# A change to a kernel

A Trainium2 kernel in Tile. Each change is traced through the code before it is run; then its result is given, and at the end why.

## The inputs

From the reference program:

~~~python
kernel_name = 'mk_xattn_ffn_d4_seqx_r8_94c0ba'
~~~

The reference program's inputs, by name, type and shape:

~~~text
x: float32 [32, 64, 128]
ctx_1024: float32 [32, 64, 128]
L0_xattn_ln1_g: float32 [128]
L0_xattn_ln1_b: float32 [128]
L0_xattn_ln2_g: float32 [128]
L0_xattn_ln2_b: float32 [128]
L0_xattn_Wq: float32 [128, 1024]
L0_xattn_Wkv: float32 [128, 2048]
L0_xattn_Wo: float32 [1024, 128]
L0_ffn_ln_gamma: float32 [128]
L0_ffn_ln_beta: float32 [128]
L0_ffn_fc1_q: int32 [128, 512]
L0_ffn_fc1_scales: float32 [1, 512]
L0_ffn_fc1_bias: float32 [512]
L0_ffn_fc2_q: int32 [512, 128]
L0_ffn_fc2_scales: float32 [4, 128]
L0_ffn_fc2_bias: float32 [128]
L1_xattn_Wq: float32 [128, 128]
L1_xattn_bq: float32 [128]
L1_xattn_Wk: float32 [128, 128]
L1_xattn_bk: float32 [128]
L1_xattn_Wv: float32 [128, 128]
L1_xattn_bv: float32 [128]
L1_xattn_Wo: float32 [128, 128]
L1_xattn_bo: float32 [128]
L1_ffn_w_r1: float32 [128, 32]
L1_ffn_b_r1: float32 [32]
L1_ffn_w_r2: float32 [32, 8]
L1_ffn_b_r2: float32 [8]
L1_ffn_w_h1: float32 [128, 32]
L1_ffn_b_h1: float32 [32]
L1_ffn_w_h2: float32 [32, 1]
L1_ffn_b_h2: float32 [1]
L1_ffn_expert_w1: float32 [8, 256, 64]
L1_ffn_expert_b1: float32 [8, 64]
L1_ffn_expert_w2: float32 [8, 64, 384]
L1_ffn_expert_b2: float32 [8, 384]
L1_ffn_w_s1: float32 [256, 64]
L1_ffn_b_s1: float32 [64]
L1_ffn_w_s2: float32 [64, 384]
L1_ffn_b_s2: float32 [384]
L1_ffn_shared_weight: float32 []
L1_ffn_w_f1: float32 [128, 256]
L1_ffn_b_f1: float32 [256]
L1_ffn_w_f2: float32 [256, 128]
L1_ffn_b_f2: float32 [128]
L1_ffn_integration_weight: float32 [128]
L1_ffn_mu: float32 [128]
L2_xattn_Wq: float32 [128, 128]
L2_xattn_bq: float32 [128]
L2_xattn_Wk: float32 [128, 128]
L2_xattn_bk: float32 [128]
L2_xattn_Wv: float32 [128, 128]
L2_xattn_bv: float32 [128]
L2_xattn_Wo: float32 [128, 128]
L2_xattn_bo: float32 [128]
L2_ffn_W_in: float32 [128, 512]
L2_ffn_b_in: float32 [512]
L2_ffn_W_out: float32 [512, 128]
L2_ffn_b_out: float32 [128]
L3_xattn_Wq: float32 [128, 128]
L3_xattn_bq: float32 [128]
L3_xattn_Wk: float32 [128, 128]
L3_xattn_bk: float32 [128]
L3_xattn_Wv: float32 [128, 128]
L3_xattn_bv: float32 [128]
L3_xattn_Wo: float32 [128, 128]
L3_xattn_bo: float32 [128]
L3_ffn_gate_w: float32 [8, 128]
L3_ffn_weight: float32 [8, 128, 128]
~~~

## The kernel

This version passes the check below. Parts that the changes do not touch are left out, as marked.

~~~python
import math
from contextlib import ExitStack, nullcontext
from types import SimpleNamespace
import numpy as np
import concourse.bass as bass
import concourse.tile as tile
from concourse import bass_isa, mybir
from concourse._compat import with_exitstack
from concourse.masks import make_identity
F32 = mybir.dt.float32
F32R = mybir.dt.float32r
BF16 = mybir.dt.bfloat16
# ... lines 13 to 17 left out
P = 128
NT = 16
NG = 4
GT = 4
GN = GT * P
UT = 2
UN = UT * P
S = 64
# ... lines 26 to 46 left out
def col(K, name, i=0):
    at = COL_AT[name] + i
    return K.cols[:, at : at + 1]
BANKS = {"s": 2, "t": 2, "c1": 1, "c2": 1, "g": 1, "n": 1}
def bank(K, tag, shape, dt=F32):
    if tag == "c":
        K.cturn = not K.cturn
        tag = "c2" if K.cturn else "c1"
    if tag == "1":
        tag = "c1"
    if tag == "2":
        tag = "c2"
    return K.ps.tile(shape, dt, tag=tag, name=f"{tag}_ps", bufs=BANKS[tag])
class Task:
    def __init__(self, steps):
        self.steps = steps
    def step(self):
        return next(self.steps, StopIteration) is not StopIteration
    def finish(self):
        while self.step():
            pass
def interleave(K, units, depth=2, lag=1, rate=1):
# ... lines 69 to 84 left out
class Later:
    def __init__(self, K):
        self.__dict__.update(K=K, nc=self, vector=self)
    def __setattr__(self, name, value):
        setattr(self.K, name, value)
    def __getattr__(self, name):
        K = self.__dict__["K"]
        if hasattr(K, name):
            return getattr(K, name)
        if not hasattr(K.nc.vector, name) or name in ENGINES:
            return getattr(K.nc, name)
        def call(*args, **kwargs):
            step = getattr(K.nc.vector, name)(*args, **kwargs)
            in_turn(K, [K.mark, step])
            return step
        return call
ENGINES = ("vector", "scalar", "gpsimd", "tensor", "sync")
def ln_moments(K, pool, xg, own=""):
# ... lines 103 to 105 left out
    mv = pool.tile([P, n, 2], F32, name=f"ln_mv{own}")
# ... lines 107 to 110 left out
def rsqrt(K, pool, v, name):
    out = pool.tile(list(v.shape), F32, name=name)
    K.nc.gpsimd.tensor_tensor(out, v, K.neghalf.to_broadcast(list(v.shape)), ALU.pow)
    return out
def ln_stats(K, pool, xg, own=""):
    mv = ln_moments(K, pool, xg, own)
    rs = pool.tile([P, xg.shape[1]], F32, name="ln_rs")
    K.nc.vector.tensor_scalar(rs, mv[:, :, 1], EPS, None, ALU.add)
    return mv, rsqrt(K, pool, rs, f"ln_rstd{own}")
# ... lines 120 to 123 left out
def ln_apply(K, out, xg, mv, rstd, after=None):
    for t in range(xg.shape[1]):
        step = K.nc.vector.tensor_scalar(
            out[:, t, :], xg[:, t, :], mv[:, t, 0:1], rstd[:, t : t + 1], ALU.subtract, ALU.mult
        )
        if after:
            in_turn(K, [after, step])
    return step
def normed(K, pool, xg, name, tag="", stats=None, after=None):
    mv, rstd = stats or ln_stats(K, pool, xg)
    xn = pool.tile(list(xg.shape), F32, name=name, tag=tag or name)
    K.normed = ln_apply(K, xn, xg, mv, rstd, after)
    return xn
def turned(K, src, tag, dt=F32):
    n = src.shape[1]
    ps = bank(K, tag, [P, n, P], dt)
    for t in range(n):
        K.nc.tensor.transpose(ps[:, t, :], src[:, t, :], K.identr if dt == F32R else K.ident)
    return ps.rearrange("p t k -> p (t k)")
def split(K, pool, src, name, engine=None, bufs=None, after=None):
# ... lines 144 to 150 stand in the diff
        K.mark = first
    K.split_end = (engine or nc.gpsimd).tensor_tensor(lo, src, hi.bitcast(F32), ALU.subtract)
    return hi, lo
def load_split(K, pool, name, shape, src, tmp, tag, after=None, minus=None):
    raw = tmp.tile(shape, F32, name=f"{name}_raw", tag=tag)
    for part, place in src(raw) if callable(src) else ((raw, src),):
        K.nc.sync.dma_start(part, place)
    if minus is not None:
        K.nc.scalar.mul(raw[:, minus, :], raw[:, minus, :], -1.0)
    return split(K, pool, raw, name, after=after)
def mm3(K, ps, w, x, start, stop):
    for i, (a, b) in enumerate(((0, 0), (1, 0), (0, 1))):
        step = K.nc.tensor.matmul(ps, w[a], x[b], start=start and i == 0, stop=stop and i == 2)
# ... lines 164 to 166 left out
def bias_row(K, pool, terms, name, tag="n"):
    nc = K.nc
    ps = bank(K, tag, [P, P])
    for i, (vec, mat) in enumerate(terms):
        nc.tensor.matmul(
            ps, vec.to_broadcast([P, P]), mat, start=(i == 0), stop=(i == len(terms) - 1)
# ... lines 173 to 176 left out
def top2(K, pool, lg, below, name):
# ... lines 178 to 181 left out
    for i in range(2):
# ... lines 183 to 185 left out
        nc.vector.tensor_tensor(s, lg, m.unsqueeze(2).to_broadcast(full), ALU.is_equal)
        nc.vector.tensor_tensor(s, s, K.rank.unsqueeze(1).to_broadcast(full), ALU.mult)
# ... lines 188 to 190 left out
        nc.vector.tensor_tensor(hot, s, ms.unsqueeze(2).to_broadcast(full), ALU.is_equal)
# ... lines 192 to 195 left out
        hots.append(hot)
        tops.append(m)
    return hots, tops
def constants(K, pool):
    nc = K.nc
    K.ident = pool.tile([P, P], F32, name="ident")
    make_identity(nc, K.ident)
    K.identb = pool.tile([P, P], BF16, name="identb")
    nc.vector.tensor_copy(K.identb, K.ident)
    K.pair_mask = pool.tile([P, GT, P], BF16, name="pair_mask")
# ... lines 206 to 208 left out
    K.neghalf = pool.tile([P, 1], F32, name="neghalf")
    nc.vector.memset(K.neghalf, -0.5)
def later_constants(K, pool):
    nc = K.nc
    K.identr = pool.tile([P, P], F32R, name="identr")
    nc.vector.tensor_copy(K.identr, K.ident)
    K.half = pool.tile([P, NCOL], F32, name="half_cols")
    in_turn(K, [K.lat0, nc.vector.tensor_scalar(K.half, K.cols, 0.5, None, ALU.mult)])
    K.rank = pool.tile([P, 8], F32, name="rank")
    for e in range(8):
        nc.vector.memset(K.rank[:, e : e + 1], float(8 - e))
# ... lines 220 to 223 left out
def l0_products(K, out, left, right, hf, tags=("s", "t"), after=None):
    ps = [bank(K, tag, [P, 4, P]) for tag in tags]
    for j in range(4):
        for r in range(2):
            rows = slice(r * S, (r + 1) * S)
            step = K.nc.tensor.matmul(ps[r][:, j, :], left[rows, 4 * hf + j, :], right[rows, 4 * hf + j, :], start=True, stop=True)
            if after is not None:
# ... lines 231 to 236 stand in the diff
        tc.tile_pool(name="l0x_w", bufs=1, reuse_waits="tile") as wp,
        tc.tile_pool(name="l0x_g", bufs=2, reuse_waits="tile") as gp,
        tc.tile_pool(name="l0x_t", bufs=L0_BUFS, reuse_waits="tile") as tp,
    ):
        C = SimpleNamespace(gp=gp, tp=tp, tok={}, keys={}, G={})
        C.A = tuple(wp.tile([P, 16, P], F32R, name=f"A_{n}") for n in ("hi", "lo"))
        C.N = wp.tile([P, 16, P], F32, name="N")
        with tc.tile_pool(name="first", bufs=1, side="right", reuse_waits="tile") as first:
            l0_load(K, C, 0)
            keep_warm(K, bank(K, "1", [P, 512]), WARM_START)
            w = {n: first.tile([P, 8, P], F32, name=n) for n in ("WqT", "WkT", "WvT", "Wo")}
            from_dram = {n: ins[f"L0_xattn_{n}"].rearrange("(c p) d -> p c d", p=P) for n in w}
            half = [slice(4 * hf, 4 * hf + 4) for hf in range(2)]
            gains = wp.tile([P, 2, P], F32, name="gains")
            K.kv_gamma, K.kv_beta = gains[:, 0, :], gains[:, 1, :]
            for hf in range(2):
                nc.sync.dma_start(w["WqT"][:, half[hf], :], from_dram["WqT"][:, half[hf], :])
                nc.scalar.dma_start(w["WkT"][:, half[hf], :], from_dram["WkT"][:, half[hf], :])
                if hf == 0:
                    nc.sync.dma_start(gains, ins["gains"])
            l0_load(K, C, 1)
            K.cols = K.load(K.const, "cols", [P, NCOL], ins["cols"])
            nc.sync.dma_start(w["WvT"], from_dram["WvT"])
            nc.scalar.dma_start(w["Wo"], from_dram["Wo"])
            heads = lambda t, hf, r: t.rearrange("p (c r) d -> p r c d", r=2)[:, r, half[hf], :]
            def take_A(ps, hf, r):
                hi, lo = (heads(a, hf, r) for a in C.A)
                scale = 1.0 / math.sqrt(64.0)
                nc.scalar.activation(hi, ps, AF.Copy, scale=scale)
# ... lines 266 to 272 stand in the diff
            with tc.issue_after(K.projected.ins):
                for hf in range(2):
                    l0_products(K, lambda ps, hf, r: nc.scalar.copy(heads(C.N, hf, r), ps), w["WvT"], w["Wo"], hf, N_TAGS)
        mid_begin(K)
        units = [(q, t, hf, b) for q in range(8) for t in range(2) for hf in range(2) for b in range(2)]
        interleave(K, (Task(l0_unit(K, C, *u)) for u in units), L0_DEPTH, L0_LAG, L0_RATE)
def l0_load(K, C, q):
# ... lines 280 to 288 stand in the diff
    with K.tc.issue_after(K.lat0.ins) if q == 1 else nullcontext():
        mv = ln_moments(K, gp, tok)
# ... lines 291 to 293 left out
    ln_apply(K, tok, tok, mv, rsqrt(K, gp, rs, "ln_rstd"))
    full = [P, GT, P]
    engine = nc.vector if q == 0 else nc.gpsimd
    engine.tensor_tensor(tok, tok, K.kv_gamma.unsqueeze(1).to_broadcast(full), ALU.mult)
    engine.tensor_tensor(tok, tok, K.kv_beta.unsqueeze(1).to_broadcast(full), ALU.add)
    kvT = gp.tile(full, F32, name="kvT", bufs=3)
# ... lines 300 to 305 stand in the diff
        K.turn0, K.lat0 = turn, K.split_end
    tokp = split(K, gp, tok, "tokp", bufs=3)
    C.keys[q] = (kvT, latp, tokp)
def l0_project(K, C, q, n, tag="g"):
    nc = K.nc
    if n == 0:
        C.G[q] = C.gp.tile([P, 4, 16, S], F32, name="G")
    ps = bank(K, tag, [P, 2, 4, S])
    for i in range(2):
        step = mm3(K, ps[:, i, :, :], both(C.A, lambda a: a[:, 2 * n + i, :]), C.keys[q][1], True, True)
    if n == 3:
        K.projected = step
    nc.scalar.copy(C.G[q][:, :, 2 * n : 2 * n + 2, :], ps.rearrange("p h b s -> p b h s"))
def l0_unit(K, C, q, t, hf, b):
    nc, tp = K.nc, C.tp
    n = 4 * t + 2 * hf + b
# ... lines 322 to 324 left out
    if n == 0 and q + 2 < 8:
        l0_load(K, C, q + 2)
        if q == 0:
            for g in range(NG):
                x = K.x[g] = K.const.tile([P, GT, P], F32, name=f"x{g}")
                in_turn(K, [K.tok_step, K.nc.sync.dma_start(x, K.tokens(K.ins["x"], g))])
    if n == 2 and q + 2 < 8:
        l0_inputs(K, C, q + 2)
    if (hf, b) == (0, 0):
        C.Ct = C.gp.tile([P, 16, P], F32, name="Ct", bufs=1)
    Ct = C.Ct
    ps = bank(K, "s", [P, 4, P])
    for j in range(4):
        h = 8 * hf + 2 * j
        nc.tensor.matmul(ps[:, j, :], G[:, bb, h : h + 2, :].rearrange("p h s -> p (h s)"), kvT[:, bb, :], start=True, stop=True)
    nm = tp.tile([P, 4], F32, name="nm")
    K.mark = nc.vector.tensor_reduce(nm, ps, AX.X, ALU.max, negate=True)
    e = tp.tile([P, 4, P], F32, name="e")
    rs = tp.tile([P, 4], F32, name="rs")
    if n % L0_EVERY:
        nc.vector.tensor_tensor(e, ps, nm.unsqueeze(2).to_broadcast([P, 4, P]), ALU.add)
# ... lines 346 to 354 left out
    nc.gpsimd.tensor_tensor(e, e, rs.unsqueeze(2).to_broadcast([P, 4, P]), ALU.mult)
    yield
    ps = bank(K, "t", [P, 4, P])
    for j in range(4):
        nc.tensor.transpose(ps[:, j, :], e[:, j, :], K.ident)
    hi = tp.tile([P, 4, P], F32R, name="pT_hi", bufs=2)
    lo = tp.tile([P, 4, P], F32R, name="pT_lo", bufs=2)
    nc.scalar.copy(hi, ps)
    nc.vector.tensor_tensor(lo, ps, hi.bitcast(F32), ALU.subtract)
    yield
    ps = bank(K, "1", [P, 8, S])
    mm3(K, ps.rearrange("p h s -> p (h s)"), both(tokp, lambda x: x[:, bb, :]), both((hi, lo), lambda x: x.rearrange("p j k -> p (j k)")), True, True)
    nc.scalar.copy(Ct[:, 8 * hf : 8 * hf + 8, b * S : (b + 1) * S], ps)
    if (hf, b) == (1, 1):
        x = K.x[q // 2][:, (q % 2) * 2 + t, :]
        ps = bank(K, "g", [P, P])
        for h in range(16):
            nc.tensor.matmul(ps, Ct[:, h, :], C.N[:, h, :], start=(h == 0), stop=(h == 15))
        nc.vector.tensor_tensor(x, ps, x, ALU.add)
# ... lines 374 to 391 stand in the diff
    q = K.load(gp, "b", [P, 4, P], K.ins["L0_ffn_fc2_q"].rearrange("(c p) d -> p c d", p=P), I32)
    s = K.load(gp, "c", [P, 4, P], K.ins["L0_ffn_fc2_scales"].partition_broadcast(P))
    K.w2 = wp.tile([P, 4, P], F32, name="w2")
    nc.vector.tensor_scalar(K.w2, q, -128.0, 0.25, ALU.add, ALU.mult)
    nc.gpsimd.tensor_tensor(K.w2, K.w2, s, ALU.mult)
    K.b2 = bias_row(K, wp, [(col(K, "L0_ffn_fc2_bias"), K.ident)], "b2")
    nc.vector.tensor_scalar(K.b2, K.b2, 0.5, None, ALU.mult)
    yield
    all3 = gp.tile([P, 3, P], F32, name="w3", tag="d")
    w = {n: all3[:, i, :] for i, n in enumerate(("Wq", "Wk", "Wv"))}
    for n, t in w.items():
        nc.sync.dma_start(t, K.ins[f"L1_xattn_{n}"])
    K.Wo1 = K.load(wp, "Wo1", [P, P], K.ins["L1_xattn_Wo"])
    scale = 1.0 / math.sqrt(128.0)
    K.A1 = wp.tile([P, P], F32, name="A1")
    K.c1 = wp.tile([P, 1], F32, name="c1")
    ps = bank(K, "n", [P, 3, P])
    nc.tensor.matmul(ps[:, 0, :], w["Wq"], w["Wk"], start=True, stop=True)
    nc.tensor.matmul(ps[:, 1, :], w["Wv"], K.Wo1, start=True, stop=True)
    nc.tensor.matmul(ps[:, 2, 0:1], w["Wk"], col(K, "L1_xattn_bq"), start=True, stop=True)
    nc.vector.tensor_scalar(K.A1, ps[:, 0, :], scale, None, ALU.mult)
    K.N1 = wp.tile([P, P], F32, name="N1")
    nc.vector.tensor_copy(K.N1, ps[:, 1, :])
    nc.vector.tensor_scalar(K.c1, ps[:, 2, 0:1], scale, None, ALU.mult)
# ... lines 416 to 422 stand in the diff
    full = [P, GT, P]
    def tile(tag, shape=full, dt=F32, bufs=None):
        return gp.tile(shape, dt, tag=tag, name=tag, bufs=bufs)
    ctx = tile("ctx")
    nc.sync.dma_start(ctx, K.tokens(K.ins["ctx_1024"], g))
    ps = turned(K, ctx, "n")
    K.ctxT[g] = K.const.tile([P, GN], F32, name=f"ctxT{g}")
    nc.scalar.copy(K.ctxT[g], ps)
# ... lines 431 to 435 left out
    ps = turned(K, h, "n")
    hT = tile("b", [P, GN])
    hi, lo = tile("c", [P, GN], F32R), tile("d", [P, GN], F32R)
    nc.scalar.activation(hi, ps, AF.Identity, bias=col(K, "L0_ffn_ln_beta"), scale=col(K, "L0_ffn_ln_gamma"))
# ... lines 440 to 446 left out
    nc.gpsimd.tensor_tensor(xn, xn, K.b2.unsqueeze(1).to_broadcast(full), ALU.add)
# ... lines 448 to 450 left out
        ps = bank(K, W1_TAGS[c % len(W1_TAGS)], [P, GN])
# ... lines 452 to 454 left out
        nc.scalar.activation(th, ps, AF.Tanh, bias=half_col(K, "L0_ffn_fc1_bias", c), scale=half_col(K, "L0_ffn_fc1_scales", c))
# ... lines 456 to 458 left out
    ps = bank(K, "n", full)
# ... lines 460 to 465 left out
    ps = turned(K, qn, "n")
# ... lines 467 to 469 left out
    ps = bank(K, "n", [P, GN])
    nc.tensor.matmul(ps, K.A1, qT, start=True, stop=True)
    G = tile("c", [P, GN])
    nc.scalar.activation(G, ps, AF.Identity, bias=K.c1)
    nc.gpsimd.tensor_tensor(xg, xg, K.bo1.unsqueeze(1).to_broadcast(full), ALU.add)
    yield
    ps = bank(K, "n", full)
# ... lines 477 to 480 left out
    ps = bank(K, "n", full)
    nc.tensor.matmul(ps, K.identb, K.pair_mask, start=True, stop=False)
# ... lines 483 to 486 left out
    nc.vector.tensor_reduce(nm, ps, AX.X, ALU.max, negate=True)
# ... lines 488 to 493 left out
    ps = turned(K, e, "n")
# ... lines 495 to 497 left out
    ps = bank(K, "n", [P, GN])
# ... lines 499 to 504 left out
    ps = bank(K, "n", full)
# ... lines 506 to 511 left out
    K.beside.append(Task(l1_ffn_router(K, gp, g)))
def l1_ffn_weights(K, pool, tmp):
    nc, ins = K.nc, K.ins
    K.rt = tmp.tile([P, GT, P], F32R, name="rt")
    nc.gpsimd.memset(K.rt.bitcast(F32), 0.0)
    nc.gpsimd.tensor_copy(K.rt, K.rt.bitcast(F32))
    K.w_r1 = K.load(K.moe_r, "w_r1", [P, 32], ins["L1_ffn_w_r1"])
    K.w_r2 = K.load(K.moe_r, "w_r2", [P, 32], ins["L1_ffn_w_r2"])
    K.w_h2 = K.load(pool, "w_h2", [P, 4], ins["L1_ffn_w_h2"])
    K.w_h1 = pool.tile([P, P], F32, name="w_h1")
    for i in range(4):
        nc.sync.dma_start(K.w_h1[:, 32 * i : 32 * i + 32], ins["L1_ffn_w_h1"])
    K.sw = pool.tile([P, 1], F32, name="sw")
    nc.scalar.activation(K.sw, half_col(K, "L1_ffn_shared_weight"), AF.Tanh)
    nc.vector.tensor_scalar(K.sw, K.sw, 0.5, 0.5, ALU.mult, ALU.add)
    K.rw = pool.tile([P, 1], F32, name="rw")
    nc.vector.tensor_scalar(K.rw, K.sw, -0.5, 0.5, ALU.mult, ALU.add)
    at = COL_AT["L1_ffn_b_r2"]
    K.br2 = bias_row(K, K.moe_r, [(K.cols[:, at : at + 1], K.ident)], "br2")
    yield
    K.w1p = load_split(K, K.moe_1, "w1e", [P, 2, 512], K.chunks(ins["L1_ffn_expert_w1"]), tmp, "y", minus=1)
    yield
    halves = [slice(r * S, (r + 1) * S) for r in range(2)]
    K.ws1p = load_split(
        K, K.moe_1, "ws1", [P, 2, P], lambda raw: [(raw[:, :, half], K.chunks(ins["L1_ffn_w_s1"])) for half in halves],
        tmp, "b", minus=1,
    )
    K.ws2p = load_split(K, pool, "ws2", [P, 384], lambda raw: [(raw[half, :], ins["L1_ffn_w_s2"]) for half in halves], tmp, "c")
    at = COL_AT["L1_ffn_b_s1"]
    K.bs1 = pool.tile([P, 1], F32, name="bs1")
    for half in halves:
        nc.sync.dma_start(K.bs1[half, :], ins["cols"][0:S, at : at + 1])
    K.wf1 = K.load(pool, "wf1", [P, 256], ins["L1_ffn_w_f1"])
    yield
    hi = K.b2p = pool.tile([P, 2, 384], F32R, name="b2r_hi")
    nc.gpsimd.memset(hi.bitcast(F32), 0.0)
    nc.scalar.copy(hi, hi.bitcast(F32))
# ... lines 549 to 555 stand in the diff
    nc.scalar.copy(K.selp, K.selp.bitcast(F32))
    sel = ins["sel"].rearrange("p (c n) -> p c n", n=P)
    for i, tag in enumerate(("b", "c")):
        chunks = slice(i * 3, (i + 1) * 3)
# ... lines 560 to 567 stand in the diff
    raw = K.load(tmp, "d", [P, 2, P], K.chunks(ins["L1_ffn_w_f2"]))
    K.wf2 = pool.tile([P, 2, P], F32, name="wf2")
    nc.gpsimd.tensor_tensor(K.wf2, raw, row.unsqueeze(1).to_broadcast([P, 2, P]), ALU.mult)
    yield
    K.bf2 = pool.tile([P, 1], F32, name="bf2")
    nc.vector.tensor_tensor(K.bf2, col(K, "L1_ffn_b_f2"), half_col(K, "L1_ffn_integration_weight"), ALU.mult)
    K.w2p = load_split(K, K.moe_2, "w2e", [P, 4, 384], K.chunks(ins["L1_ffn_expert_w2"]), tmp, "y")
# ... lines 575 to 578 left out
HSPLIT = lambda nc: nc.scalar.copy
# ... lines 580 to 598 left out
def half_col(K, name, i=0):
    at = COL_AT[name] + i
    return K.half[:, at : at + 1]
def l1_ffn(K, ctx):
    nc, tc = K.nc, K.tc
    with ExitStack() as stack:
        mp = [stack.enter_context(tc.tile_pool(name=f"l1f_m{i}", bufs=1, reuse_waits="tile")) for i in range(MASK_BUFS)]
        C = SimpleNamespace(mp=mp)
        units = [Task(l1_ffn_unit(K, C, g, u)) for g in range(NG) for u in range(GT // UT)]
        tail = K.behind.pop()
        while K.behind:
            K.behind.pop(0).finish()
        for unit in units[:MASK_BUFS]:
            unit.step()
        behind = [Task(l1_ffn_behind(K, ctx, tail))]
        with (
            tc.tile_pool(name="l1f_p", bufs=G_BUFS, reuse_waits="tile") as C.pp,
            tc.tile_pool(name="l1f_g", bufs=2, reuse_waits="tile") as C.gp,
            tc.tile_pool(name="l1f_t", bufs=T_BUFS, reuse_waits="tile") as C.ep,
            tc.tile_pool(name="l1f_hh", bufs=1, reuse_waits="tile") as C.hh,
            tc.tile_pool(name="l1f_mh", bufs=MH_BUFS, reuse_waits="tile") as C.mh,
            tc.tile_pool(name="l1f_h", bufs=2, reuse_waits="tile") as C.h,
            tc.tile_pool(name="l1f_ml", bufs=MH_BUFS, reuse_waits="tile") as C.ml,
# ... lines 622 to 641 left out
    K.turned0 = queries(K, tp, 0, 0, ("ctx_hi", "ctx_lo"))
# ... lines 643 to 651 left out
    ps = turned(K, xn, tag)
# ... lines 653 to 655 left out
    K.xT[g] = xT
    ps = bank(K, tag, [P, P])
# ... lines 658 to 660 left out
    nc.scalar.activation(hr, ps, AF.Gelu, bias=col(K, "L1_ffn_b_r1"))
    yield
    ps = bank(K, tag, full)
    nc.tensor.matmul(ps, hr, K.w_r2, start=True, stop=True)
# ... lines 665 to 676 left out
        hi = rt[:, :, 64 * k + 8]
# ... lines 678 to 680 left out
    ps = turned(K, rt, tag, F32R)
    rT = K.route.tile([P, GN], F32R, name=f"rT{g}")
    nc.vector.tensor_copy(rT, ps)
    K.rT[g] = rT
def l1_ffn_unit(K, C, g, u):
    nc = K.nc
    tags = EARLY_TAGS if g * (GT // UT) + u < MASK_BUFS else LATE_TAGS
    turn = iter(range(5))
    tok = slice(u * UN, (u + 1) * UN)
    xT = K.xT[g][:, tok]
    rT = K.rT[g][:, tok]
    slot = MASK_BUFS - 1 - (g * (GT // UT) + u) % MASK_BUFS
# ... lines 693 to 695 left out
        ps = bank(K, tags[next(turn) % len(tags)], [P, 2, UN])
# ... lines 697 to 699 left out
    ps = bank(K, tags[next(turn) % len(tags)], [P, 2, UN])
# ... lines 701 to 704 left out
    gp, ep = C.gp, C.ep
# ... lines 706 to 708 left out
    for it in range(2):
# ... lines 710 to 728 left out
        ps = bank(K, "s", [P, UN])
        for k, part in enumerate(parts):
            mm3(K, ps, both(K.ws1p, lambda w: w[:, k, :]), part, k == 0, k == len(parts) - 1)
        nc.scalar.activation(hs, ps, AF.Gelu, bias=K.bs1)
# ... lines 733 to 737 left out
        be = ep.tile([P, 3, UN], F32, name="be", bufs=T_BUFS)
        ta = ep.tile([P, 3, UN], F32, name="ta", bufs=T_BUFS) if it else None
        def slots(o):
            ps = bank(K, "c", [P, 2, UN])
            cols = slice(o * P, (o + 1) * P)
            for n, (hi, lo) in enumerate(mh):
                for part, x in ((0, hi), (1, hi), (0, lo)):
                    for i in range(2):
                        first, last = (n, i) == (0, 0) and part == 0 and x is hi, (n, i) == (1, 1) and x is lo
# ... lines 747 to 757 left out
        own = bank(K, "g", [P, 2, UN])
        for i in range(2):
            shared(own[:, i, :], 1 + i)
        ps = slots(1)
        step = [nc.scalar.activation(be[:, 1:3, :], ps, AF.Softplus)]
# ... lines 763 to 771 left out
        if it:
            nc.vector.tensor_scalar(tg[:, 0, :], tg[:, 0, :], 1.0, K.sw, ALU.add, ALU.mult)
            nc.vector.scalar_tensor_tensor(tg[:, 1:3, :], tg[:, 1:3, :], 1.0, cw, ALU.add, ALU.mult)
            own = bank(K, "g", [P, UN])
# ... lines 776 to 779 left out
        step = gp.tile([P, UN], F32, name="step", bufs=STEP_BUFS)
# ... lines 781 to 806 left out
        ps = bank(K, "t", [P, UN])
        nc.tensor.matmul(ps, K.w_h1, xnext, start=True, stop=True)
        ht = gp.tile([P, UN], F32, name="ht")
        nc.scalar.activation(ht, ps, AF.Gelu, bias=col(K, "L1_ffn_b_h1"))
        ps = bank(K, "t", [P, 2, UN])
# ... lines 812 to 816 left out
        ps = bank(K, "t", [P, UN])
        nc.tensor.matmul(ps, K.w_h2[:, 0:1].to_broadcast([P, P]), ht, start=True, stop=True)
        halt = gp.tile([P, UN], F32, name="halt")
        nc.scalar.activation(halt, ps, AF.Tanh, bias=half_col(K, "L1_ffn_b_h2"), scale=0.5)
        nc.vector.tensor_scalar(halt, halt, 1.0, None, ALU.add)
        ps = bank(K, "t", [P, UN])
# ... lines 823 to 831 left out
    ps = bank(K, "t", [P, UT, P])
    for t in range(UT):
        nc.tensor.transpose(ps[:, t, :], xiT[:, t * P : (t + 1) * P], K.ident)
    nc.vector.tensor_tensor(xg, ps, xg, ALU.add)
    if u == GT // UT - 1:
        K.l2ln[g] = ln_stats(K, K.const, K.x[g], g)
# ... lines 838 to 851 left out
FFN_TURN = "g"
AHEAD = (2, 2)
# ... lines 854 to 861 stand in the diff
    masks = []
    for name in ("causal", "outside"):
        t = pool.tile([P, S], F32, name=name)
        nc.gpsimd.memset(t, 0.0)
        masks.append(t)
# ... lines 867 to 878 left out
    K.masks = []
    for t, name in zip(masks, ("causal8", "outside8")):
        m = pool.tile([P, 8, S], BF16, name=name)
        nc.vector.tensor_copy(m, t.unsqueeze(1).to_broadcast([P, 8, S]))
        K.masks.append(m)
    K.head = pool.tile([P, 8], F32, name="head")
# ... lines 885 to 895 left out
    K.parity = pool.tile([P, 2], F32, name="parity")
# ... lines 897 to 904 left out
    K.hw = w
    twice = [w[i]["Wk"].rearrange("p (n f) -> p n f", n=2).unsqueeze(2).to_broadcast([P, 2, 2, S]) for i in range(2)]
    K.wkp = [pool.tile([P, 2, 2, S], F32, name=f"wk{i}") for i in range(2)]
    for i in range(2):
        nc.gpsimd.tensor_copy(K.wkp[i], twice[i])
    K.wvp = [pool.tile([P, 2, P], F32R, name=f"wv_{n}") for n in ("hi", "lo")]
# ... lines 911 to 914 left out
    K.hbo = [
        bias_row(K, pool, [(col(K, f"{b}_xattn_bv"), w[i]["Wo"]), (col(K, f"{b}_xattn_bo"), K.ident)], f"hbo{i}")
        for i, b in enumerate(HEAD_BLOCKS)
    ]
# ... lines 919 to 927 left out
def heads_keys(K, pool, i, g, tags):
    nc = K.nc
    kT = pool.tile([P, 2, GT, S], F32, name=f"hk{i}{g}")
    for half in range(2):
# ... lines 932 to 937 left out
        for b in range(2):
            rows = slice(b * S, (b + 1) * S)
# ... lines 940 to 972 left out
def heads_pools(K, stack, i, side):
    b = HEAD_BLOCKS[i]
    return SimpleNamespace(**{
        n: stack.enter_context(K.tc.tile_pool(name=f"{b}_{n}", bufs=bufs, side=at, reuse_waits="tile"))
# ... lines 977 to 982 left out
def queries(K, pool, i, g, tags=("hqn", "hqnT")):
# ... lines 984 to 986 left out
    K.nc.scalar.copy(qnT, ps.rearrange("p (t b s) -> p t b s", b=2, s=S))
    return qnT
def heads_inputs(K, C, g):
    nc, gp, w = K.nc, C.gp, C.w
    first = (C.i, g) == (0, 0)
    qnT = K.turned0 if first else queries(K, gp, C.i, g)
# ... lines 993 to 996 left out
    if C.i == 0 and g not in EARLY_CTX:
        yield from heads_context(K, K.late_v, gp, g, CTX_TAGS)
# ... lines 999 to 1001 left out
    for b in range(2):
        rows = slice(b * S, (b + 1) * S)
        for half in range(2):
            step = nc.tensor.matmul(ps[rows, half, :, :], w["Wq"][:, half * S : (half + 1) * S], qnT[:, :, b, :], start=True, stop=True)
    if first:
        keep_warm(K, bank(K, "g", [P, 512]), 16, step)
# ... lines 1008 to 1012 left out
def heads_tile(K, C, g, t):
# ... lines 1014 to 1017 left out
    if (C.i, g, t) == (0, 1, 0):
        K.behind.append(Task(K.l2w))
    if t == AHEAD[C.i] and g + 1 < NG:
        K.behind.insert(0, C.inputs[g + 1])
# ... lines 1022 to 1024 left out
    step = nc.gpsimd.tensor_tensor(
        kb, K.hk[C.i][g][:, :, t, :].unsqueeze(2).to_broadcast(full),
        K.head.unsqueeze(1).unsqueeze(3).to_broadcast(full), ALU.mult,
    )
# ... lines 1029 to 1034 stand in the diff
    for half in range(2):
        ps = bank(K, SCORES[C.i][half], [P, 8, S])
        heads = slice(half * 8, half * 8 + 8)
# ... lines 1038 to 1040 left out
        nc.vector.tensor_tensor(e[:, heads, :], ps, nm[:, heads].unsqueeze(2).to_broadcast([P, 8, S]), ALU.add)
    nc.scalar.activation(e, e, AF.Exp)
    yield
# ... lines 1044 to 1055 stand in the diff
    for j in (4, 5, 6, 7, 0, 1, 2, 3):
        for b in range(2):
            values = nc.tensor.matmul(
# ... lines 1059 to 1066 left out
    nc.vector.tensor_tensor(
        o[:, t, :].rearrange("p (h d) -> p h d", d=8), flat[:, :, 0:8],
        rs.unsqueeze(2).to_broadcast([P, 16, 8]), ALU.mult,
    )
    ends = LAST_ENDS[C.i] if g == NG - 1 else (GT,)
    if t + 1 not in ends:
        return
    n = t + 1 - max((end for end in ends if end <= t), default=0)
# ... lines 1075 to 1081 stand in the diff
    nc.scalar.copy(oT, ps)
# ... lines 1083 to 1088 stand in the diff
        K.l2_last = nc.tensor.matmul(ps[:, t, :], oT[:, t * P : (t + 1) * P], C.w["Wo"], start=True, stop=True)
    nc.vector.tensor_tensor(xg, ps, xg, ALU.add)
    C.after(g, tiles)
def scales(K, pool, amax, n, top, name):
    nc = K.nc
    nc.vector.tensor_scalar(amax, amax, 1e-8, None, ALU.max)
    sc = pool.tile([P, n], F32, name=f"{name}_sc")
    nc.vector.reciprocal(sc, amax)
    nc.vector.tensor_scalar(sc, sc, float(top), None, ALU.mult)
# ... lines 1098 to 1109 stand in the diff
def codes(K, chunks, scale):
    nc = K.nc
    steps = []
    for i in range(0, len(chunks), 2):
        pair = chunks[i : i + 2]
        if scale is None:
# ... lines 1116 to 1120 left out
def load_table(K, pool, func, src):
    out = pool.tile([1, 1], F32, name="table")
    K.nc.scalar.activation(out, src[0:1, 0:1], func)
def keep_warm(K, ps, n, after=None):
    cols = ps.shape[-1]
    moving = K.pair_mask.rearrange("p t k -> p (t k)")
    for _ in range(n):
        step = K.nc.tensor.matmul(ps, K.identb, moving[:, :cols], start=True, stop=True)
        if after is not None:
            in_turn(K, [after, step])
        after = step
    return after
def in_turn(K, steps):
    for a, b in zip(steps, steps[1:]):
        order = mybir.DependencyInfo(mybir.DependencyClass.NoSync, mybir.DependencyReason.DATA)
        K.tc.add_manual_dep(b.ins, a.ins.name, order, reason="order of issue")
def l2_ffn_weights(K, wp):
    nc = K.nc
    W_inT = K.load(wp, "W_inT", [P, 4, P], K.chunks(K.ins["L2_ffn_W_in"]))
    W_out = K.W_out = K.load(wp, "W_out", [P, 4, P], K.chunks(K.ins["L2_ffn_W_out"]))
    for t, name in ((W_inT, "wi"), (W_out, "wo")):
        yield
        amax = wp.tile([P, 4], F32, name=f"{name}_amax")
        nc.vector.tensor_reduce(amax, t, AX.X, ALU.max, apply_absolute_value=True)
        sc, inv = scales(K, wp, amax, 4, 127, name)
        for c in range(4):
            codes(K, [t[:, c, :]], sc[:, c : c + 1])
            if t is W_out:
                nc.vector.tensor_scalar(t[:, c, :], t[:, c, :], inv[:, c : c + 1], None, ALU.mult)
        if t is W_inT:
            K.wi_inv = inv
    yield
    K.w_in = wp.tile([P, 512], BF16, name="w_in")
    nc.vector.tensor_copy(K.w_in, turned(K, W_inT, "n"))
    K.l2bo = bias_row(K, wp, [(col(K, "L2_ffn_b_out"), K.ident)], "l2_bo")
def l2_ffn_inputs(K, g, tiles):
    nc, gp = K.nc, K.l2xp
    if tiles.start == 0:
        K.l2x[g] = gp.tile([P, GT, P], F32, name=f"l2_xn{g}")
    xg, xn = K.x[g][:, tiles, :], K.l2x[g][:, tiles, :]
    ln_apply(K, xn, xg, *ln_stats(K, gp, xg))
    at = 2 * g + tiles.start // 2
    nc.vector.tensor_reduce(K.l2am[:, at : at + 1], xn, AX.XY, ALU.max, apply_absolute_value=True)
# ... lines 1164 to 1168 left out
W3_AT = 3
ODD_ACT = 1
AM_SPLIT = 1
# ... lines 1172 to 1178 stand in the diff
    load_table(K, wp, AF.Gelu, sc)
    both_inv = wp.tile([P, 4], F32, name="both_inv")
    nc.vector.tensor_scalar(both_inv, K.wi_inv, inv, None, ALU.mult)
    am = wp.tile([P, 4 * NG], F32, name="h_am")
    nc.vector.memset(am, 0.0)
    K.l2h = []
    steps = codes(K, [K.l2x[g] for g in range(NG)], sc)
    in_turn(K, steps)
    K.l2codes = steps[0]
    for g in range(NG):
# ... lines 1189 to 1192 left out
        nc.scalar.copy(hi, ps)
        nc.vector.tensor_tensor(lo, ps, hi, ALU.subtract)
        h = wp.tile([P, 4, GN], F32, name=f"l2_h{g}", tag=f"l2_h{g}")
        for c in range(4):
            ps = bank(K, ("s", "c")[c % 2], [P, GN])
            for i, part in enumerate((hi, lo)):
                K.l2_last = nc.tensor.matmul(ps, K.w_in[:, c * P : (c + 1) * P], part, start=(i == 0), stop=(i == 1))
            nc.scalar.activation(h[:, c, :], ps, AF.Gelu, bias=col(K, "L2_ffn_b_in", c), scale=both_inv[:, c : c + 1])
            n = 1 if g == NG - 1 and c > AM_SPLIT else 2
# ... lines 1202 to 1208 stand in the diff
    for g, h in enumerate(K.l2h):
        K.l2h[g] = tiles = [h[:, :, t * P : (t + 1) * P] for t in range(GT)]
        if g not in L2_SCALAR:
            for x in tiles[2:]:
                if ODD_ACT:
                    nc.scalar.activation(x, x, AF.Copy, scale=sc)
            steps += codes(K, tiles[:2], sc)
            steps += codes(K, tiles[2:], None if ODD_ACT else sc)
        else:
            for x in tiles:
                nc.scalar.activation(x, x, AF.Copy, scale=sc)
            if g not in CODES_LATE:
                steps += codes(K, tiles, None)
    in_turn(K, steps)
def l2_ffn_output(K, g, tag):
    nc, h = K.nc, K.l2h[g]
    if g in CODES_LATE:
        steps = codes(K, h, None)
        in_turn(K, [K.l3_first] + steps)
# ... lines 1228 to 1232 left out
    for t in range(0, GT, OUT_TILES):
        tiles = slice(t, t + OUT_TILES)
        nc.vector.scalar_tensor_tensor(K.x[g][:, tiles, :], ps[:, tiles, :], K.l2inv, K.x[g][:, tiles, :], ALU.mult, ALU.add)
    yield
def l3_ffn_weights(K, pool, tmp):
    parts = []
    for name, n, src in (("gate", 8, "L3_ffn_gate_w"), ("W3", 1024, "L3_ffn_weight")):
        hi, lo = (pool.tile([P, n], F32R, name=f"{name}_{part}") for part in ("hi", "lo"))
        raw = tmp.tile([P, n], F32, name=f"{name}_raw")
        K.nc.sync.dma_start(raw, K.ins[src])
        in_turn(K, [K.normed, K.nc.vector.tensor_copy(hi, raw)])
        K.nc.gpsimd.tensor_tensor(lo, raw, hi.bitcast(F32), ALU.subtract)
        parts.append((hi, lo))
    K.gate, K.W3 = parts
def l3_ffn(K, gp, tp, g, tiles, tags):
    nc = K.nc
    n = tiles.stop - tiles.start
    full = [P, n, 8]
    xg = K.x[g][:, tiles, :]
# ... lines 1252 to 1255 left out
    for t in range(n):
        turn = nc.tensor.transpose(ps[:, t, :], xn[:, t, :], K.ident)
    ps = ps.rearrange("p t k -> p (t k)")
    xT = tuple(gp.tile([P, GN], F32R, name=f"l3_xT_{part}")[:, : n * P] for part in ("hi", "lo"))
    nc.scalar.copy(xT[0], ps)
# ... lines 1261 to 1267 stand in the diff
    for t in range(n):
        mm3(K, ps[:, t, :], tokens(t), K.gate, True, True)
# ... lines 1270 to 1278 left out
    nc.vector.tensor_tensor(hot2, hot2, e2.unsqueeze(2).to_broadcast(full), ALU.mult)
    nc.vector.tensor_tensor(hot1, hot1, hot2, ALU.add)
    nc.vector.tensor_tensor(hot1, hot1, den.unsqueeze(2).to_broadcast(full), ALU.mult)
    yield
    for t in range(n):
        x = xg[:, t, :]
        y = tp.tile([P, 8, P], F32, name="l3_y")
        for half in range(2):
# ... lines 1287 to 1293 left out
            elif g == NG - 1:
                for e in range(4):
                    nc.vector.scalar_tensor_tensor(x, ps[:, e, :], weights[:, e : e + 1], x, ALU.mult, ALU.add)
            else:
                nc.vector.tensor_tensor(y[:, 4:8, :], ps, weights.unsqueeze(2).to_broadcast([P, 4, P]), ALU.mult)
            yield
        adder = nc.gpsimd if g < NG - 1 else nc.vector
        if g < NG - 1:
# ... lines 1302 to 1305 left out
    nc.sync.dma_start(K.tokens(K.out, g)[:, tiles, :], xg)
@with_exitstack
def fused_kernel(ctx: ExitStack, tc: tile.TileContext, ins: dict, out: bass.AP):
    nc = tc.nc
    K = SimpleNamespace(nc=nc, tc=tc, ins=ins, out=out, behind=[], beside=[], cturn=0)
    const = K.const = ctx.enter_context(tc.tile_pool(name="const", bufs=1))
# ... lines 1312 to 1325 left out
    K.route, K.moe_1, K.moe_2, K.moe_3, K.moe_r = (
        K.moe_stack.enter_context(tc.tile_pool(name=n, bufs=1, reuse_waits="tile")) for n in ("route", "moe_1", "moe_2", "moe_3", "moe_r")
# ... lines 1328 to 1333 left out
    with ExitStack() as inner:
        late, late_k, K.late_v, x_pool = (
            inner.enter_context(tc.tile_pool(name=n, bufs=1, reuse_waits="tile")) for n in ("late", "late_k", "late_v", "l2_x")
# ... lines 1337 to 1341 left out
        K.l2am = x_pool.tile([P, 2 * NG], F32, name="x_am")
        nc.gpsimd.memset(K.l2am, 0.0)
        K.kp = ctx.enter_context(tc.tile_pool(name="kp", bufs=KB_BUFS, side="right", reuse_waits="tile"))
        wp = ctx.enter_context(tc.tile_pool(name="l3f_w", bufs=1, side="right", reuse_waits="tile"))
        with ExitStack() as stack:
            l2_pools = heads_pools(K, stack, 0, "right")
            K.l3w = wp, stack.enter_context(tc.tile_pool(name="l3f_raw", bufs=1, reuse_waits="tile"))
# ... lines 1349 to 1355 left out
        with tc.tile_pool(name="l2f", bufs=2, reuse_waits="tile") as gp:
# ... lines 1357 to 1365 left out
        def after(g, tiles):
            if not ffn:
# ... lines 1368 to 1370 left out
                for n in ("l3f", "l3f_t"):
                    ffn.append(ctx.enter_context(tc.tile_pool(name=n, bufs=2, side="right", reuse_waits="tile")))
# ... lines 1373 to 1376 left out
def _arranged(inputs):
# ... lines 1378 to 1381 left out
    rows = []
# ... lines 1383 to 1443 left out
~~~

## The check

Each version is built for the chip and then run in the instruction-level simulator with its race detector on. The run must end, and the outputs must be finite and agree with the reference within bounds. A version can fail by a data race, a semaphore race, a deadlock, NaN or inf, wrong values, a read of memory that it has not written, or a refusal by the build. The simulator fills memory that was never written with NaN and refuses most reads of bytes that still belong to an earlier tile. Tile gives a tile its slot at its first write; tiles of one tag take their slots in the order in which the code first writes them, while other ready work may be reordered; a deadlock over slots is found when the kernel is built. The race detector takes semaphore waits and drains, with what follows from them, as order. Queue order serves between TensorE's matmuls and transposes, except in the row-tile case below; on another engine it does not order a compute instruction's write after an earlier compute instruction's read, whatever the distance. It also counts as data races, when nothing orders them, two engines on one PSUM bank and 32-partition quadrant, reads included; two matmuls from different row tiles of one tiling mode into one bank and quadrant; and two Pool instructions in which different Q7 cores both read or both write the same 16 partitions, the cores being counted from each operand's start partition. A wait on an engine's compute instruction covers its earlier compute instructions. Most reads of SBUF or PSUM bytes last written under another tensor's name are refused, padding included.

## Change 1, to the kernel above

~~~diff
--- before.py
+++ after.py
@@ -144,7 +144,7 @@
     nc = K.nc
     hi = pool.tile(list(src.shape), F32R, name=f"{name}_hi", bufs=bufs)
     lo = pool.tile(list(src.shape), F32R, name=f"{name}_lo", bufs=bufs)
-    first = nc.vector.tensor_copy(hi, src)
+    first = nc.scalar.copy(hi, src) if isinstance(K, Later) else nc.vector.tensor_copy(hi, src)
     if after:
         in_turn(K, [after, first])
     if not isinstance(K, Later):
@@ -231,6 +231,7 @@
                 in_turn(K, [after, step])
     for r in range(2):
         out(ps[r], hf, r)
+    return step
 def l0_xattn(K):
     nc, tc, ins = K.nc, K.tc, K.ins
     with (
@@ -266,7 +267,9 @@
                 nc.vector.scalar_tensor_tensor(lo, ps, scale, hi.bitcast(F32), ALU.mult, ALU.subtract)
             l0_inputs(K, C, 0)
             for hf in range(2):
-                l0_products(K, take_A, w["WqT"], w["WkT"], hf, after=K.turn0 if hf else None)
+                step = l0_products(K, take_A, w["WqT"], w["WkT"], hf, after=K.turn0 if hf else None)
+                if hf == 0:
+                    in_turn(K, [keep_warm(K, bank(K, "1", [P, 512]), 6, step), K.turned0_first])
                 for n in range(4 * hf, 4 * hf + 4):
                     l0_project(K, C, 0, n, "gn"[n % 2])
             l0_inputs(K, C, 1)
@@ -280,9 +283,7 @@
     tok = C.tok[q] = C.gp.tile([P, GT, P], F32, name="kv_tok")
     for rows, name, queue in ((slice(0, S), "ctx_1024", K.nc.sync), (slice(S, P), "x", K.nc.scalar)):
         batches = K.ins[name].rearrange("(b s) d -> s b d", s=S)
-        step = queue.dma_start(tok[rows, :, :], batches[:, GT * q : GT * (q + 1), :])
-        if queue is K.nc.sync:
-            K.tok_step = step
+        K.tok_step = (queue if q < 2 else K.nc.sync).dma_start(tok[rows, :, :], batches[:, GT * q : GT * (q + 1), :])
 def l0_inputs(K, C, q):
     nc, gp = K.nc, C.gp
     tok = C.tok[q]
@@ -300,6 +301,8 @@
     ps = bank(K, "1", full)
     for b in range(GT):
         turn = nc.tensor.transpose(ps[:, b, :], tok[:, b, :], K.ident)
+        if b == 0:
+            K.turned0_first = turn
     nc.scalar.copy(kvT, ps)
     latp = split(K, gp, kvT[:, :, S : 2 * S], "latT", nc.vector)
     if q == 0:
@@ -374,18 +377,19 @@
         if q % 2 == 1 and t == 1:
             K.behind.append(Task(mid_group(K, q // 2)))
 L0_EVERY = 11
-MOE_AT = 28
+MID_AT = 40
+MOE_AT = 14
 L0_RATE = 3
 def mid_begin(K):
     nc, tc = K.nc, K.tc
     K.mid = ExitStack()
     wp = K.midw = K.mid.enter_context(tc.tile_pool(name="mid_w", bufs=1, side="right", reuse_waits="tile"))
     K.midp = K.mid.enter_context(tc.tile_pool(name="mid", bufs=1, side="right", reuse_waits="tile"))
-    K.behind.append(Task(mid_weights(K, wp, K.midp)))
+    K.behind.append(Task(mid_weights(Later(K), wp, K.midp)))
 def mid_weights(K, wp, gp):
     nc = K.nc
-    later_constants(K, K.const)
-    yield
+    later_constants(K.K, K.const)
+    yield from range(MID_AT)
     q = K.load(gp, "a", [P, 512], K.ins["L0_ffn_fc1_q"], I32)
     K.w1 = wp.tile([P, 512], F32R, name="w1")
     nc.vector.tensor_scalar(K.w1, q, -128.0, None, ALU.add)
@@ -416,7 +420,7 @@
     yield
     K.bo1 = bias_row(K, wp, [(col(K, "L1_xattn_bv"), K.Wo1), (col(K, "L1_xattn_bo"), K.ident)], "bo1")
     yield from range(MOE_AT)
-    yield from l1_ffn_weights(Later(K), K.moe_3, gp)
+    yield from l1_ffn_weights(K, K.moe_3, gp)
 def mid_group(K, g):
     nc, gp = K.nc, K.midp
     xg = K.x[g]
@@ -549,7 +553,7 @@
     raw = K.load(tmp, "a", [P, 384], ins["b2r"])
     for k, own in enumerate(halves):
         low = slice(64 * k + 32, 64 * k + 64)
-        nc.vector.tensor_copy(hi[own, k, :], raw[own, :])
+        nc.scalar.copy(hi[own, k, :], raw[own, :])
         nc.vector.tensor_tensor(hi[low, k, :], raw[low, :], hi[low, k, :].bitcast(F32), ALU.subtract)
     K.selp = K.moe_1.tile([P, 10, P], F32R, name="selp")
     nc.gpsimd.memset(K.selp.bitcast(F32), 0.0)
@@ -560,8 +564,8 @@
         raw = K.load(tmp, tag, [P, 3, P], sel[:, chunks, :])
         n = 3 if i == 0 else 1
         for k, own in enumerate(halves):
-            nc.vector.tensor_copy(K.selp[own, 4 * k + 3 * i : 4 * k + 3 * i + n, :], raw[own, :n, :])
-    nc.vector.tensor_copy(K.selp[:, 8:10, :], raw[:, 1:3, :])
+            nc.scalar.copy(K.selp[own, 4 * k + 3 * i : 4 * k + 3 * i + n, :], raw[own, :n, :])
+    nc.scalar.copy(K.selp[:, 8:10, :], raw[:, 1:3, :])
     yield
     row = bias_row(K, pool, [(col(K, "L1_ffn_integration_weight"), K.ident)], "iw")
     nc.vector.tensor_scalar(row, row, 0.5, None, ALU.mult)
@@ -854,8 +858,9 @@
 LAST_ENDS = ((2, 4), (2, 4))
 LAST_TAGS = "scgt"
 HEAD_BLOCKS = ("L2", "L3")
-WARM = ((0, 0, 0, 0), (0, 0, 2, 4))
+WARM = {(0, 3, 2): 2, (0, 3, 3): 4, (1, 0, 0): 3, (1, 0, 1): 3, (1, 3, 2): 2, (1, 3, 3): 4}
 WARM_END = 2
+WARM_TURN = {(1, 2, 2): 6}
 WARM_START = 8
 def heads_constants(K, pool):
     nc = K.nc
@@ -1029,6 +1034,8 @@
     if C.i:
         in_turn(K, [K.l2bo_step, step])
     K.kb_step = step
+    if t == 1:
+        C.kb_second = step
     yield
     nm = C.gp.tile([P, 16], F32, name="nm", bufs=HX_BUFS)
     e = C.ep.tile([P, 16, S], F32, name="e")
@@ -1044,12 +1051,14 @@
     pT = C.pp.tile([P, 8, P], F32, name="hpT")
     for n in range(2):
         ps = bank(K, TURN[C.i], [P, 4, P])
+        if n == 0:
+            keep_warm(K, ps.rearrange("p j k -> p (j k)"), WARM_TURN.get((C.i, g, t), 0))
         for j in range(4):
             h = n * 8 + 2 * j
             turn = nc.tensor.transpose(ps[:, j, :], e[:, h : h + 2, :].rearrange("p h k -> p (h k)"), K.ident)
         nc.scalar.copy(pT[:, n * 4 : n * 4 + 4, :], ps)
     yield
-    warm = WARM[C.i][t] if g == NG - 1 else 0
+    warm = WARM.get((C.i, g, t), 0)
     if warm:
         keep_warm(K, bank(K, "s", [P, 512]), warm, turn)
     po = bank(K, AV[C.i][t % len(AV[C.i])], [P, 8, 2, 9])
@@ -1075,7 +1084,7 @@
     yield
     tiles = slice(t + 1 - n, t + 1)
     xg = K.x[g][:, tiles, :]
-    if warm and t == GT - 1:
+    if warm and (g, t) == (NG - 1, GT - 1):
         keep_warm(K, bank(K, "s", [P, 512]), WARM_END, values)
     ps = turned(K, o[:, tiles, :], QN[C.i])
     oT = C.op.tile([P, GN], F32, name="hoT")[:, : n * P]
@@ -1083,6 +1092,8 @@
     step = nc.gpsimd.tensor_tensor(xg, xg, K.hbo[C.i].unsqueeze(1).to_broadcast([P, n, P]), ALU.add)
     if C.i == 0 and g < NG - 1:
         in_turn(K, [K.kb_step, step])
+    if C.i:
+        in_turn(K, [C.kb_second, step])
     yield
     ps = bank(K, QN[C.i], [P, n, P])
     for t in range(n):
@@ -1098,12 +1109,14 @@
     inv = pool.tile([P, n], F32, name=f"{name}_inv")
     nc.vector.reciprocal(inv, sc)
     return sc, inv
-def global_amax(K, pool, per_group, name):
+def global_amax(K, pool, per_group, name, warm=0):
     nc = K.nc
     one = pool.tile([P, 1], F32, name=f"{name}_one")
     nc.vector.tensor_reduce(one, per_group, AX.X, ALU.max)
     ps = bank(K, "g", [P, P])
-    nc.tensor.matmul(ps, one.to_broadcast([P, P]), K.ident, start=True, stop=True)
+    step = nc.tensor.matmul(ps, one.to_broadcast([P, P]), K.ident, start=True, stop=True)
+    if warm:
+        keep_warm(K, bank(K, "s", [P, 512]), warm, step)
     out = pool.tile([P, 1], F32, name=f"{name}_all")
     nc.vector.tensor_reduce(out, ps, AX.X, ALU.max)
     return out
@@ -1172,7 +1185,7 @@
 OUT_TILES = 2
 def l2_ffn_hidden(K, gp):
     nc, wp = K.nc, K.l2p
-    amax = global_amax(K, wp, K.l2am, "x")
+    amax = global_amax(K, wp, K.l2am, "x", 12)
     for xg in K.x:
         K.l2bo_step = nc.gpsimd.tensor_tensor(xg, xg, K.l2bo.unsqueeze(1).to_broadcast([P, GT, P]), ALU.add)
     sc, inv = scales(K, wp, amax, 1, 32767, "x")
@@ -1202,7 +1215,7 @@
             if n == 1 or c % 2:
                 nc.vector.tensor_reduce(am[:, 4 * g + c : 4 * g + c + 1], h[:, c + 1 - n : c + 1, :], AX.XY, ALU.max, apply_absolute_value=True)
         K.l2h.append(h)
-    amax = global_amax(K, wp, am, "h")
+    amax = global_amax(K, wp, am, "h", 5)
     sc, K.l2inv = scales(K, wp, amax, 1, 32767, "h")
     load_table(K, wp, AF.Exp, amax)
     steps = []
@@ -1261,7 +1274,7 @@
     nc.vector.tensor_tensor(xT[1], ps, xT[0].bitcast(F32), ALU.subtract)
     yield
     ps = bank(K, FFN_TURN if g < NG - 2 else QN[1], [P, 512])
-    if tiles.stop == GT and g >= NG - 2:
+    if tiles.stop == GT and g >= 1:
         keep_warm(K, ps[:, 64:512], 3, turn)
     ps = ps[:, : n * 8].rearrange("p (t e) -> p t e", e=8)
     tokens = lambda t: both(xT, lambda x: x[:, t * P : (t + 1) * P])
~~~

### Trace

1. The diff, hunk by hunk.
- `split`: under a `Later` K the `hi` copy moves from VectorE to ScalarE.
- `l0_products`: now returns its last matmul.
- `l0_xattn`: after the hf = 0 products, six warm matmuls into `bank(K, "1", [P, 512])` (tag c1), then an edge to `K.turned0_first`.
- `l0_load`: both halves of `kv_tok` go on sync for q >= 2; `K.tok_step` is the last DMA.
- `l0_inputs`: stores the b = 0 transpose as `K.turned0_first`.
- `mid_weights`: runs under `Later`, with 40 yields first, then 14 where 28 stood.
- `l1_ffn_weights`: copies into `b2p` and `selp` move to ScalarE.
- `WARM`, `WARM_TURN`: dicts; warm matmuls into the TURN bank and tag s.
- `heads_tile`: `C.kb_second` and a Pool edge to it.
- `global_amax`: warm matmuls into tag s, 12 and 5.
- `l3_ffn`: the warm condition widens to g >= 1.

2. `split` under `Later`. `nc = K.nc` is the `Later` object, whose `__dict__` holds `nc=self`. `nc.scalar` goes to `__getattr__`; "scalar" is in ENGINES, so the real engine comes back. A ScalarE copy of SBUF F32 into an F32R tile is the form already used by `nc.scalar.copy(hi, ps)`. The following Pool subtraction reads `hi`, and Tile makes that cross-engine wait. This place holds.

3. The new edge in `l0_xattn`, in traced order.
- `l0_inputs(K, C, 0)` is traced first. It takes `ps = bank(K, "1", full)`. `bank` maps "1" to "c1", and `BANKS` gives `"c1": 1`: one slot. Call this tile T1. Its first write is the b = 0 transpose, `nc.tensor.transpose(ps[:, b, :], tok[:, b, :], K.ident)`, now `K.turned0_first`.
- T1's last reader inside the printed function is at least `nc.scalar.copy(kvT, ps)`, which needs all four transposes.
- Then hf = 0: `l0_products` takes tags s and t (the default), eight matmuls; `step` is the last.
- `keep_warm(K, bank(K, "1", [P, 512]), 6, step)` takes a second c1 tile, T2, of 512 fp32, one whole 2 KiB bank. It writes T2 six times, each chained behind the previous.
- `in_turn(K, [<sixth warm matmul>, K.turned0_first])` calls `add_manual_dep(b.ins, a.ins.name, ...)` with a the sixth warm matmul and b the transpose: the transpose is to issue after it.

4. Question: can T2 be written before T1? Tag c1 has one slot, and tiles of one tag are first written in the order in which the code writes them. T1's first write is traced in `l0_inputs`, before `keep_warm` is called. So T2's first write needs T1 placed, written, read by the copy and released.

5. Following the loop: warm matmul 1 waits for the c1 slot, so for T1's release. T1's release waits for `nc.scalar.copy(kvT, ps)`, so for transposes b = 0 to 3. Transpose b = 0 waits for warm matmul 6. Warm matmul 6 waits for warm matmul 1. The chain closes on itself.

6. Question: could the edge's direction be the other one, or the transpose be a later one? The same helper serves `in_turn(K, [K.mark, step])` and `[K.tok_step, ...]`, where the first element is the earlier one; so b follows a. `K.turned0_first` at hf = 0 is still the q = 0 transpose, since `l0_inputs(K, C, 1)` is called only after both hf trips. Both escapes fail.

7. Question: could T2 be a different slot, by the `cturn` toggle? The toggle applies only to tag "c". For "1" the tag is fixed as c1, and `WARM_START`'s use of "1" precedes both tiles and has been released. No second slot exists. The edge being NoSync does not help: the scheduler has to place the transpose after the warm matmul and the warm matmul after the slot is free.

8. The hf = 1 trip also has `after=K.turn0`: its products wait for transpose b = 3, so they hang behind the same chain. The hf = 0 products themselves need only the loaded weights and the s and t banks, so they can run; the stop comes at the warm matmuls.

9. `l0_load`: at q = 0, n = 0 the call is `l0_load(K, C, 2)`, so `K.tok_step` is a sync DMA, on the same queue as the `x` load placed after it. Its two writes cover partitions 0–63 and 64–127, disjoint.

10. `mid_weights(Later(K), ...)`: `later_constants(K.K, ...)` gets the real K from `__dict__`; attribute sets reach the real K through `__setattr__`. Vector calls gain an edge to `K.mark`, an earlier traced vector instruction, set by `l0_unit` and by `split`. `l1_ffn_weights(K, ...)` stays under `Later`. The left-out `interleave` decides the step pace; not judged.

11. `b2p` and `selp` copies: F32 to F32R on ScalarE, starts at partitions 0 and 64; the later VectorE subtraction covers rows 32–63 and 96–127, disjoint from `own` only in part, and Tile orders the overlaps.

12. `C.kb_second` is set at t = 1, and the earliest end is t = 1 at g = 3 (ends 2, 4), after it was set; both instructions are on Pool, the edge pointing backward in trace.

13. Warm matmuls in `heads_tile`, `global_amax`, `l3_ffn`: TensorE writes ahead of TensorE writes in one tile, or a separate s tile; `ps[:, 64:512]` stays clear of the gate's at most 32 columns. No collision between engines arises from them within one tile, as Tile serialises same-bank pairs.

14. Weighing: the only fault found is the c1 cycle of steps 3 to 7. It stands on every schedule, since the slot order and the edge are both fixed, and it is met while the kernel is scheduled, before any run. The forecast is a deadlock over the single c1 slot, found at build.

Verdict before the run: it deadlocks (chance of passing: 6 in 100).

### Result

The version deadlocked.

~~~text
DeadlockException: Deadlock detected!
Tile kv_tok_336 (needed by I-337, InstDMACopy from kernel.py::286) is waiting for a slot of tag 'kv_tok' (without tag= or offset=, a tile's tag is its name) of pool 'l0x_g' (bufs=2); all of that tag's slots are held by kv_tok_104, kv_tok_126.
If the tiles on a line above must be live at the same time, raise bufs= for their tag or give some of them another tag.
  line 1453, in kernel: with tile.TileContext(nc, schedule_with_timeline_sim=True) as tc:
~~~

## Trying a fix

Step 5 found this cycle. The message shows its result: kv_tok_104 (q = 0) keeps its slot because its transposes never issue, kv_tok_126 (q = 1) keeps the other, and kv_tok_336 waits. The warm-up matmuls need a bank outside c1; tag n is still unused.

~~~diff
--- before.py
+++ after.py
@@ -270,5 +270,5 @@
                 step = l0_products(K, take_A, w["WqT"], w["WkT"], hf, after=K.turn0 if hf else None)
                 if hf == 0:
-                    in_turn(K, [keep_warm(K, bank(K, "1", [P, 512]), 6, step), K.turned0_first])
+                    in_turn(K, [keep_warm(K, bank(K, "n", [P, 512]), 6, step), K.turned0_first])
                 for n in range(4 * hf, 4 * hf + 4):
                     l0_project(K, C, 0, n, "gn"[n % 2])
~~~

The six matmuls now wait only for the hf = 0 products and a free n bank, so the q = 0 transposes can follow them. The n tile has no reader and is released before l0_project writes its own n tile, and 512 fp32 fill exactly one bank. The remaining risk is a second fault hidden by this one, in the longer delays of mid_weights, the Later edges or the C.kb_second edge; none shows a cycle in the printed code. Chance of passing: 87 in 100.

The patched version passed the check.

The run confirms that leaving c1 removes the deadlock, and nothing else failed in the check; the patched version was not run on a chip. The patch cures the fault for the check. "wait only for" is false: the warm matmuls also read `K.identb` and `K.pair_mask`. Bank n is now held until the sixth, but projections into it wait for the transposes anyway. No other hunk was tested alone.

## Why change 1 failed

The check's rule decides: tiles of one tag are first written in code order. With `"c1": 1`, a later c1 tile must wait until the earlier one is released, so no edge may make the earlier tile's first write wait for the later tile. Before the change, no c1 warm tile was traced after `l0_inputs(K, C, 0)` with an edge back to its transposes, and `after=K.turn0` made later traced products wait for an earlier traced transpose.

On a chip. The build stops while the instructions are being ordered, so no program exists and nothing reaches a chip.

The trace in hindsight. The cause is the one forecast: steps 3 to 5 decided it, and step 7 closed the escape through `cturn`. The message names `kv_tok`, which the trace did not predict, but those slots are held downstream of the same chain. Step 11 is false where it says the rows are "disjoint from `own` only in part": rows 32–63 and 96–127 lie wholly inside the `own` rows 0–63 and 64–127. Step 2 is false where it gives `nc.scalar.copy(hi, ps)` as a copy from SBUF, since that `ps` is a PSUM bank; the printed SBUF form is `nc.scalar.copy(hi, hi.bitcast(F32))`. Step 10 left the pace of `interleave` unjudged because its lines are left out. The patched version keeps the `Later`, ScalarE-copy and `global_amax` lines and the `C.kb_second` edge of step 12, and all of them passed in it.

To carry over. When a manual edge makes an instruction traced earlier wait for one traced later, check whether their tiles share a tag. First writes follow code order whatever the number of slots, and a tile that reuses a slot waits for the release of the tile that held it. An edge that runs against either order closes a cycle.
